# Early activation-table warm-up on the scalar engine, and loading the tensor engine's loop bounds one node tile ahead in the edge-counting block

A Trainium2 kernel in raw Bass, reviewed for correctness before it was run.

## The reference

~~~python
import numpy as np
import jax
import jax.numpy as jnp
def _softmax(x, axis=-1):
    return jax.nn.softmax(x, axis=axis)
def _gelu(x):
    return jax.nn.gelu(x, approximate=True)
def _silu(x):
    return jax.nn.silu(x)
def _sigmoid(x):
    return jax.nn.sigmoid(x)
def _layernorm(x, axis=-1, eps=1e-05):
    m = jnp.mean(x, axis=axis, keepdims=True)
    v = jnp.var(x, axis=axis, keepdims=True)
    return (x - m) / jnp.sqrt(v + eps)
def _scatter_add(tgt, idx, src, axis=0):
    return tgt.at[idx].add(src)
def _segment_sum(src, seg, n):
    return jax.ops.segment_sum(src, seg, n)
kernel_name = 'mk_gnn_ffn_d1_gnn_r8_d88586'
def setup_inputs(seed: int=0):
    np.random.seed(seed)
    _w = jnp.asarray
    def _rec_inputs():
        import jax
        import jax.numpy as jnp
        _gk = jax.random.key(seed)
        x = -6.415e-05 + 1 * jax.random.normal(jax.random.fold_in(_gk, 1), (1250, 512), jnp.float32)
        src = jax.random.randint(jax.random.fold_in(_gk, 2), (20000,), 0, 1250, jnp.int32)
        dst = jax.random.randint(jax.random.fold_in(_gk, 3), (20000,), 0, 1250, jnp.int32)
        _o = jnp.argsort(dst, stable=True)
        src = src[_o]
        dst = dst[_o]
        return (x, src, dst)
    x, src, dst = _rec_inputs()
    def _L0_gnn_setup():
        import jax, jax.numpy as jnp
        import numpy as np
        D = 512
        H = 8
        DH = D // H
        F = 256
        L = 2
        N = 2500
        E = 40000
        EPS = 1e-05
        def _xavier(key, shape):
            fan_out, fan_in = (shape[-2], shape[-1])
            lim = float(np.sqrt(6.0 / (fan_in + fan_out)))
            return jax.random.uniform(key, shape, jnp.float32, -lim, lim)
        def _batchnorm(x, g, b):
            mu = jnp.mean(x, axis=0)
            var = jnp.mean(jnp.square(x - mu), axis=0)
            return (x - mu) * jax.lax.rsqrt(var + EPS) * g + b
        def _layernorm(x, g, b):
            mu = jnp.mean(x, axis=-1, keepdims=True)
            var = jnp.mean(jnp.square(x - mu), axis=-1, keepdims=True)
            return (x - mu) * jax.lax.rsqrt(var + EPS) * g + b
        key = jax.random.key(seed)
        ks = jax.random.split(key, 12)
        src = jax.random.normal(ks[0], (N, D), jnp.float32)
        edge_index = jax.random.randint(ks[1], (2, E), 0, N)
        return {'src': src, 'edge_index': edge_index, 'Wq': _xavier(ks[2], (L, D, D)), 'bq': jnp.zeros((L, D), jnp.float32), 'Wk': _xavier(ks[3], (L, D, D)), 'Wv': _xavier(ks[4], (L, D, D)), 'Wo': _xavier(ks[5], (L, D, D)), 'bo': jnp.zeros((L, D), jnp.float32), 'W1': _xavier(ks[6], (L, F, D)), 'b1': jnp.zeros((L, F), jnp.float32), 'W2': _xavier(ks[7], (L, D, F)), 'b2': jnp.zeros((L, D), jnp.float32), 'g1': jnp.ones((L, D), jnp.float32), 'beta1': jnp.zeros((L, D), jnp.float32), 'g2': jnp.ones((L, D), jnp.float32), 'beta2': jnp.zeros((L, D), jnp.float32), 'ln_g': jnp.ones((D,), jnp.float32), 'ln_b': jnp.zeros((D,), jnp.float32)}
    _L0_gnn_all = _L0_gnn_setup()
    _L0_gnn_in = {k: v for k, v in _L0_gnn_all.items() if k in ('Wq', 'bq', 'Wk', 'Wv', 'Wo', 'bo', 'W1', 'b1', 'W2', 'b2', 'g1', 'beta1', 'g2', 'beta2', 'ln_g', 'ln_b')}
    del _L0_gnn_all
    def _L0_ffn_setup():
        import jax, jax.numpy as jnp
        import numpy as np
        MARK_AX = 0
        OP_AND = 1
        OP_OR = 2
        OP_XOR = 3
        ALU_LO = 16
        ALU_HI = 32
        AX_CARRY_LO = 48
        AX_CARRY_HI = 64
        OUTPUT_LO = 80
        OUTPUT_HI = 96
        NIB_A = 0
        NIB_B = 1
        OP_START = 16
        RESULT = 64
        GE_DIM = 160
        N_ROWS = 8
        B, S, D = (8, 512, 512)
        def _decode_nibble(x_bd, start):
            bits = x_bd[..., start:start + 16] > 0.5
            return jnp.argmax(bits, axis=-1).astype(x_bd.dtype)
        def _mlp2(x, w1, b1, w2, b2):
            h = jax.nn.relu(jnp.einsum('bsrd,de->bsre', x, w1) + b1)
            return jnp.einsum('bsrd,de->bsre', h, w2) + b2
        def _forward(x_bd, and_w1, and_b1, and_w2, and_b2, or_w1, or_b1, or_w2, or_b2, xor_w1, xor_b1, xor_w2, xor_b2):
            a_lo = _decode_nibble(x_bd, ALU_LO)
            a_hi = _decode_nibble(x_bd, ALU_HI)
            b_lo = _decode_nibble(x_bd, AX_CARRY_LO)
            b_hi = _decode_nibble(x_bd, AX_CARRY_HI)
            Bsz, Ssz, _ = x_bd.shape
            x_ge = jnp.zeros((Bsz, Ssz, N_ROWS, GE_DIM), x_bd.dtype)
            x_ge = x_ge.at[..., 0, NIB_A].set(a_lo).at[..., 1, NIB_A].set(a_hi)
            x_ge = x_ge.at[..., 0, NIB_B].set(b_lo).at[..., 1, NIB_B].set(b_hi)
            x_ge = x_ge.at[..., :, OP_START + 28].set(x_bd[..., OP_OR, None])
            x_ge = x_ge.at[..., :, OP_START + 29].set(x_bd[..., OP_XOR, None])
            x_ge = x_ge.at[..., :, OP_START + 30].set(x_bd[..., OP_AND, None])
            y_and = _mlp2(x_ge, and_w1, and_b1, and_w2, and_b2)
            y_or = _mlp2(x_ge, or_w1, or_b1, or_w2, or_b2)
            y_xor = _mlp2(x_ge, xor_w1, xor_b1, xor_w2, xor_b2)
            is_and = x_bd[..., OP_AND] > 0.5
            is_or = x_bd[..., OP_OR] > 0.5
            is_xor = x_bd[..., OP_XOR] > 0.5
            sel = jnp.where(is_and[..., None, None], y_and, jnp.where(is_or[..., None, None], y_or, y_xor))
            active = (x_bd[..., MARK_AX] >= 0.5) & (is_and | is_or | is_xor)
            res_lo = jnp.clip(jnp.round(sel[..., 0, RESULT]), 0, 15).astype(jnp.int32)
            res_hi = jnp.clip(jnp.round(sel[..., 1, RESULT]), 0, 15).astype(jnp.int32)
            amask = active.astype(x_bd.dtype)[..., None]
            add_lo = 2.0 * jax.nn.one_hot(res_lo, 16, dtype=x_bd.dtype) * amask
            add_hi = 2.0 * jax.nn.one_hot(res_hi, 16, dtype=x_bd.dtype) * amask
            out = x_bd.at[..., OUTPUT_LO:OUTPUT_LO + 16].add(add_lo)
            out = out.at[..., OUTPUT_HI:OUTPUT_HI + 16].add(add_hi)
            return out
        key = jax.random.key(seed)
        ks = jax.random.split(key, 7)
        inp = {'x_bd': jax.random.uniform(ks[0], (B, S, D), dtype=jnp.float32)}
        for i, op in enumerate(['and', 'or', 'xor']):
            inp[op + '_w1'] = jax.random.normal(ks[1 + 2 * i], (GE_DIM, GE_DIM), jnp.float32) * 0.08
            inp[op + '_b1'] = jnp.zeros((GE_DIM,), jnp.float32)
            inp[op + '_w2'] = jax.random.normal(ks[2 + 2 * i], (GE_DIM, GE_DIM), jnp.float32) * 0.08
            inp[op + '_b2'] = jnp.zeros((GE_DIM,), jnp.float32)
        return inp
    _L0_ffn_all = _L0_ffn_setup()
    _L0_ffn_in = {k: v for k, v in _L0_ffn_all.items() if k in ('and_w1', 'and_b1', 'and_w2', 'and_b2', 'or_w1', 'or_b1', 'or_w2', 'or_b2', 'xor_w1', 'xor_b1', 'xor_w2', 'xor_b2')}
    del _L0_ffn_all
    return {'x': x, 'src': src, 'dst': dst, 'L0_gnn_Wq': _L0_gnn_in['Wq'], 'L0_gnn_bq': _L0_gnn_in['bq'], 'L0_gnn_Wk': _L0_gnn_in['Wk'], 'L0_gnn_Wv': _L0_gnn_in['Wv'], 'L0_gnn_Wo': _L0_gnn_in['Wo'], 'L0_gnn_bo': _L0_gnn_in['bo'], 'L0_gnn_W1': _L0_gnn_in['W1'], 'L0_gnn_b1': _L0_gnn_in['b1'], 'L0_gnn_W2': _L0_gnn_in['W2'], 'L0_gnn_b2': _L0_gnn_in['b2'], 'L0_gnn_g1': _L0_gnn_in['g1'], 'L0_gnn_beta1': _L0_gnn_in['beta1'], 'L0_gnn_g2': _L0_gnn_in['g2'], 'L0_gnn_beta2': _L0_gnn_in['beta2'], 'L0_gnn_ln_g': _L0_gnn_in['ln_g'], 'L0_gnn_ln_b': _L0_gnn_in['ln_b'], 'L0_ffn_and_w1': _L0_ffn_in['and_w1'], 'L0_ffn_and_b1': _L0_ffn_in['and_b1'], 'L0_ffn_and_w2': _L0_ffn_in['and_w2'], 'L0_ffn_and_b2': _L0_ffn_in['and_b2'], 'L0_ffn_or_w1': _L0_ffn_in['or_w1'], 'L0_ffn_or_b1': _L0_ffn_in['or_b1'], 'L0_ffn_or_w2': _L0_ffn_in['or_w2'], 'L0_ffn_or_b2': _L0_ffn_in['or_b2'], 'L0_ffn_xor_w1': _L0_ffn_in['xor_w1'], 'L0_ffn_xor_b1': _L0_ffn_in['xor_b1'], 'L0_ffn_xor_w2': _L0_ffn_in['xor_w2'], 'L0_ffn_xor_b2': _L0_ffn_in['xor_b2']}
def reference(x, src, dst, L0_gnn_Wq, L0_gnn_bq, L0_gnn_Wk, L0_gnn_Wv, L0_gnn_Wo, L0_gnn_bo, L0_gnn_W1, L0_gnn_b1, L0_gnn_W2, L0_gnn_b2, L0_gnn_g1, L0_gnn_beta1, L0_gnn_g2, L0_gnn_beta2, L0_gnn_ln_g, L0_gnn_ln_b, L0_ffn_and_w1, L0_ffn_and_b1, L0_ffn_and_w2, L0_ffn_and_b2, L0_ffn_or_w1, L0_ffn_or_b1, L0_ffn_or_w2, L0_ffn_or_b2, L0_ffn_xor_w1, L0_ffn_xor_b1, L0_ffn_xor_w2, L0_ffn_xor_b2):
    import jax
    import jax.numpy as jnp
    def _L0_gnn_ref(src, edge_index, Wq, bq, Wk, Wv, Wo, bo, W1, b1, W2, b2, g1, beta1, g2, beta2, ln_g, ln_b):
        import jax, jax.numpy as jnp
        import numpy as np
        D = 512
        H = 8
        DH = D // H
        F = 256
        L = 2
        N = 2500
        E = 40000
        EPS = 1e-05
        def _xavier(key, shape):
            fan_out, fan_in = (shape[-2], shape[-1])
            lim = float(np.sqrt(6.0 / (fan_in + fan_out)))
            return jax.random.uniform(key, shape, jnp.float32, -lim, lim)
        def _batchnorm(x, g, b):
            mu = jnp.mean(x, axis=0)
            var = jnp.mean(jnp.square(x - mu), axis=0)
            return (x - mu) * jax.lax.rsqrt(var + EPS) * g + b
        def _layernorm(x, g, b):
            mu = jnp.mean(x, axis=-1, keepdims=True)
            var = jnp.mean(jnp.square(x - mu), axis=-1, keepdims=True)
            return (x - mu) * jax.lax.rsqrt(var + EPS) * g + b
        n = src.shape[0]
        scaling = float(DH) ** (-0.5)
        tgt = edge_index[1]
        srcidx = edge_index[0]
        x = src
        for l in range(L):
            q = ((x @ Wq[l].T + bq[l]) * scaling).reshape(n, H, DH)
            k = (x @ Wk[l].T).reshape(n, H, DH)
            v = (x @ Wv[l].T).reshape(n, H, DH)
            scores = jnp.einsum('ehd,ehd->eh', q[tgt], k[srcidx])
            m = jax.ops.segment_max(scores, tgt, num_segments=n)
            p = jnp.exp(scores - m[tgt])
            s = jax.ops.segment_sum(p, tgt, num_segments=n)
            w = p / (s[tgt] + 1e-16)
            agg = jax.ops.segment_sum(w[:, :, None] * v[srcidx], tgt, num_segments=n)
            attn = agg.reshape(n, D) @ Wo[l].T + bo[l]
            x = _batchnorm(x + attn, g1[l], beta1[l])
            ff = jax.nn.relu(x @ W1[l].T + b1[l]) @ W2[l].T + b2[l]
            x = _batchnorm(x + ff, g2[l], beta2[l])
        return _layernorm(x, ln_g, ln_b)
    def _L0_ffn_ref(x_bd, and_w1, and_b1, and_w2, and_b2, or_w1, or_b1, or_w2, or_b2, xor_w1, xor_b1, xor_w2, xor_b2):
        import jax, jax.numpy as jnp
        import numpy as np
        MARK_AX = 0
        OP_AND = 1
        OP_OR = 2
        OP_XOR = 3
        ALU_LO = 16
        ALU_HI = 32
        AX_CARRY_LO = 48
        AX_CARRY_HI = 64
        OUTPUT_LO = 80
        OUTPUT_HI = 96
        NIB_A = 0
        NIB_B = 1
        OP_START = 16
        RESULT = 64
        GE_DIM = 160
        N_ROWS = 8
        B, S, D = (8, 512, 512)
        def _decode_nibble(x_bd, start):
            bits = x_bd[..., start:start + 16] > 0.5
            return jnp.argmax(bits, axis=-1).astype(x_bd.dtype)
        def _mlp2(x, w1, b1, w2, b2):
            h = jax.nn.relu(jnp.einsum('bsrd,de->bsre', x, w1) + b1)
            return jnp.einsum('bsrd,de->bsre', h, w2) + b2
        def _forward(x_bd, and_w1, and_b1, and_w2, and_b2, or_w1, or_b1, or_w2, or_b2, xor_w1, xor_b1, xor_w2, xor_b2):
            a_lo = _decode_nibble(x_bd, ALU_LO)
            a_hi = _decode_nibble(x_bd, ALU_HI)
            b_lo = _decode_nibble(x_bd, AX_CARRY_LO)
            b_hi = _decode_nibble(x_bd, AX_CARRY_HI)
            Bsz, Ssz, _ = x_bd.shape
            x_ge = jnp.zeros((Bsz, Ssz, N_ROWS, GE_DIM), x_bd.dtype)
            x_ge = x_ge.at[..., 0, NIB_A].set(a_lo).at[..., 1, NIB_A].set(a_hi)
            x_ge = x_ge.at[..., 0, NIB_B].set(b_lo).at[..., 1, NIB_B].set(b_hi)
            x_ge = x_ge.at[..., :, OP_START + 28].set(x_bd[..., OP_OR, None])
            x_ge = x_ge.at[..., :, OP_START + 29].set(x_bd[..., OP_XOR, None])
            x_ge = x_ge.at[..., :, OP_START + 30].set(x_bd[..., OP_AND, None])
            y_and = _mlp2(x_ge, and_w1, and_b1, and_w2, and_b2)
            y_or = _mlp2(x_ge, or_w1, or_b1, or_w2, or_b2)
            y_xor = _mlp2(x_ge, xor_w1, xor_b1, xor_w2, xor_b2)
            is_and = x_bd[..., OP_AND] > 0.5
            is_or = x_bd[..., OP_OR] > 0.5
            is_xor = x_bd[..., OP_XOR] > 0.5
            sel = jnp.where(is_and[..., None, None], y_and, jnp.where(is_or[..., None, None], y_or, y_xor))
            active = (x_bd[..., MARK_AX] >= 0.5) & (is_and | is_or | is_xor)
            res_lo = jnp.clip(jnp.round(sel[..., 0, RESULT]), 0, 15).astype(jnp.int32)
            res_hi = jnp.clip(jnp.round(sel[..., 1, RESULT]), 0, 15).astype(jnp.int32)
            amask = active.astype(x_bd.dtype)[..., None]
            add_lo = 2.0 * jax.nn.one_hot(res_lo, 16, dtype=x_bd.dtype) * amask
            add_hi = 2.0 * jax.nn.one_hot(res_hi, 16, dtype=x_bd.dtype) * amask
            out = x_bd.at[..., OUTPUT_LO:OUTPUT_LO + 16].add(add_lo)
            out = out.at[..., OUTPUT_HI:OUTPUT_HI + 16].add(add_hi)
            return out
        return _forward(x_bd, and_w1, and_b1, and_w2, and_b2, or_w1, or_b1, or_w2, or_b2, xor_w1, xor_b1, xor_w2, xor_b2)
    edge_index = jnp.stack([src, dst])
    x = x + _L0_gnn_ref(_layernorm(x, axis=-1), edge_index, L0_gnn_Wq, L0_gnn_bq, L0_gnn_Wk, L0_gnn_Wv, L0_gnn_Wo, L0_gnn_bo, L0_gnn_W1, L0_gnn_b1, L0_gnn_W2, L0_gnn_b2, L0_gnn_g1, L0_gnn_beta1, L0_gnn_g2, L0_gnn_beta2, L0_gnn_ln_g, L0_gnn_ln_b)
    x = x + _L0_ffn_ref(_layernorm(x, axis=-1)[None], L0_ffn_and_w1, L0_ffn_and_b1, L0_ffn_and_w2, L0_ffn_and_b2, L0_ffn_or_w1, L0_ffn_or_b1, L0_ffn_or_w2, L0_ffn_or_b2, L0_ffn_xor_w1, L0_ffn_xor_b1, L0_ffn_xor_w2, L0_ffn_xor_b2)[0]
    return x
_drawn_inputs = setup_inputs
def setup_inputs(seed=0):
    import zlib
    import numpy as np
    out = dict(_drawn_inputs(seed))
    spreads = {'L0_gnn_bq': (0.0, 0.289),
     'L0_gnn_bo': (0.0, 2.0),
     'L0_gnn_b1': (0.0, 0.1),
     'L0_gnn_b2': (0.0, 2.0),
     'L0_gnn_g1': (1.0, 0.2),
     'L0_gnn_beta1': (0.0, 0.1),
     'L0_gnn_g2': (1.0, 0.2),
     'L0_gnn_beta2': (0.0, 0.1),
     'L0_gnn_ln_g': (1.0, 0.2),
     'L0_gnn_ln_b': (0.0, 0.1),
     'L0_ffn_and_b1': (0.0, 2.0),
     'L0_ffn_and_b2': (0.0, 2.0),
     'L0_ffn_or_b1': (0.0, 2.0),
     'L0_ffn_or_b2': (0.0, 2.0),
     'L0_ffn_xor_b1': (0.0, 2.0),
     'L0_ffn_xor_b2': (0.0, 0.1)}
    factors = {'L0_ffn_and_w1': 145.389,
     'L0_ffn_and_w2': 154.751,
     'L0_ffn_or_w1': 200.0,
     'L0_ffn_or_w2': 200.0,
     'L0_ffn_xor_w2': 200.0,
     'L0_ffn_xor_w1': 63.906}
    for name, (base, spread) in spreads.items():
        noise = np.random.default_rng([zlib.crc32(name.encode()), seed]).standard_normal(out[name].shape)
        drawn = base * np.exp(spread * noise) if base else spread * noise
        out[name] = jnp.asarray(drawn.astype(out[name].dtype))
    for name, factor in factors.items():
        out[name] = (out[name] * factor).astype(out[name].dtype)
    return out
~~~

## The kernel before

This version passed the check below.

Parts that the change does not touch are left out, as marked.

~~~python
import concourse.bass as bass
from concourse import mybir
from concourse.alu_op_type import AluOpType as ALU
from contextlib import ExitStack
import numpy as np
F32 = mybir.dt.float32
F32R = mybir.dt.float32r
BF16 = mybir.dt.bfloat16
F16 = mybir.dt.float16
I32 = mybir.dt.int32
ACT = mybir.ActivationFunctionType
AX = mybir.AxisListType
ds = bass.ds
N, D, H, F, LAYERS, E = 1250, 512, 8, 256, 2, 20000
DH = D // H
EPS = 1e-5
P = 128
NT = 125
TILES = N // NT
DC = D // P
FC = F // P
CHUNKS = [(0, 418), (418, 416), (834, 416)]
EDGE_TILES = E // NT
STEP = 3
STEPS = 3
RING = STEPS * STEP
GROUP = 2
GN = GROUP * NT
GROUPS = TILES // GROUP
PAIRS = H // 2
NO_EDGE = 1e30
FLOOR = -1e20
GE, ROWS_GE = 160, (0, 1, 44, 45, 46)
RESULT = 64
OPS = ("and", "or", "xor")
ROUND = 2.0 ** 23
PARTS_X = (slice(0, 6), slice(6, TILES))
LOADS_X = tuple(slice(i, i + 2) for i in range(0, TILES, 2))
SPREAD = (slice(0, 120), slice(120, NT))
def gnn_ffn(nc, x, src, dst, gnn, ffn, out):
    ctx = ExitStack()
    with ctx:
        def sem(name):
            return ctx.enter_context(nc.semaphore(name))
# ... lines 45 to 60 left out
        pb = ctx.enter_context(nc.psum_tensor("banks", [P, 8, 512], F32))
# ... lines 62 to 76 left out
        bias_d = nc.dram_tensor("edge_bias", [N, N], F32, kind="Internal").ap()
        v_d = nc.dram_tensor("values", [N, D], F32, kind="Internal").ap()
        res_d = nc.dram_tensor("residual", [P, DC, N], F32, kind="Internal").ap()
        shifted_d = nc.dram_tensor("shifted", [N, D], F32, kind="Internal").ap()
# ... lines 81 to 99 left out
        EROWS = EDGE_TILES // 2
# ... lines 101 to 157 left out
        def shift(ops, tiles):
            rows = xs[:, tiles, :]
            every = shift_all[:, :].rearrange("p (a d) -> p a d", a=1).to_broadcast([NT, tiles.stop - tiles.start, D])
            return ops.tensor_tensor(rows, rows, every, ALU.add)
        def spans_of(engine, j, n=1):
            _, values = nc.values_load_multi_w_load_instructions(
                table[0:1, ds(j, n), :].rearrange("p j a -> p (j a)"), engines=[engine.engine], min_val=0, max_val=TILES * EDGE_TILES)
# ... lines 165 to 167 left out
        WT_AT = (("RL", 16384), ("RL", 0), ("RP", 0))
# ... lines 169 to 219 left out
        V_JOBS, Q_JOBS, K_JOBS = [("v", i) for i in range(TILES)], products("q", range(DC)), products("k", range(DC))
        Q_FIRST = [("q", c, n) for n in range(3) for c in range(DC)]
        JOBS = (turns("wq") + Q_FIRST[:10] + turns("wv") + Q_FIRST[10:] + V_JOBS + turns("wk") + K_JOBS,
                K_JOBS[0:8] + turns("wv") + K_JOBS[8:] + V_JOBS[0:6] + turns("wq") + V_JOBS[6:] + Q_JOBS)
        RING_OF = (dict(wq=0, wv=1, wk=2), dict(wk=1, wv=0, wq=2))
        BANKS = ((3, 3, 6, 7, 3, 4, 5, 3, 6, 7, 3, 6) + tuple((4, 5, 7, 3, 6)[i % 5] for i in range(len(JOBS[0]) - 11)),
                 tuple((t + 2) % 8 for t in range(len(JOBS[1]) + 1)))
        K_WAVE = 8
        SPLIT = ("wk", "wq", "wv", "k")
        GAP_TURNS = {0: (0, 1), 1: (2,), 2: (3,), 3: (4,)}
        GAP_REDUCES = {1: (0, 1), 2: (2,), 3: (3,), 4: (4,)}
        GAP_ENDS = (1, 4, 7, 11, 18, 22, 25, 28, 34, len(JOBS[0]))
        LOWER_FIRST = {2: 1, 5: 2, 6: 2, 8: 3, 12: 4}
        TURN_AFTER = {3: (2, 3), 4: (5, 6)}
# ... lines 234 to 243 left out
        def bank_freed(engine, layer, t):
            if JOBS[layer][t][0] in SPLIT:
                engine.wait_ge(proj["done"], split_count(layer, t + 1))
            else:
                engine.wait_ge(proj["copied"], copy_count(layer, t + 1))
        def project(pe, layer, t):
# ... lines 250 to 260 left out
            else:
# ... lines 262 to 265 left out
                for s, (i, w, h) in enumerate(steps):
                    if sum(job[1:]) == 0 and s % len(terms) == 0:
                        pe.wait_ge(proj["done"], split_count(layer, jobs.index(("w" + kind, i)) + 1))
                    edge = dict(start=s == 0, stop=s == len(steps) - 1)
                    if kind == "v":
# ... lines 271 to 301 left out
        def reduced(dve, layer, t):
# ... lines 303 to 314 left out
            else:
                r = RING_OF[layer][job[0]]
                op = nc.vector.tensor_tensor(wt_lo[r][:, job[1], :], bank, f32(wt_hi[r][:, job[1], :]), ALU.subtract)
            op.then_inc(proj["done"], 1)
        def scaled_bias(dve):
            dve.wait_ge(proj["vec"], 128)
# ... lines 321 to 327 left out
        def k_stacked(sp, layer, c):
            sp.wait_ge(proj["done"], split_count(layer, JOBS[layer].index(("k", c, 2)) + 1))
            for half in range(2):
                own, other = slice(half * DH, half * DH + DH), slice((1 - half) * DH, (1 - half) * DH + DH)
                cols = slice((2 * c + half) * N, (2 * c + half + 1) * N)
                sp.dma_start(f32(k_stack[other, cols]), f32(k_lo[c % 2][own, :])).then_inc(k_stored[c % 2], 16)
        V_PARTS = (slice(0, 3), slice(3, TILES))
# ... lines 335 to 352 left out
        PASSES = PAIRS * GROUPS
        UNITS = 4 * PASSES
        PARTS = ((0, 4), (4, 2), (6, 4))
        T_LAG, PV_LAG, LEAD = 3, 7, 1
        PV_BATCHES = {0: range(0, 2 * TILES)}
        SLOTS = 4 * (PASSES - 1) + PV_LAG + max(PV_BATCHES) + 1
# ... lines 359 to 390 left out
        ROWS = 2 * TILES
        NF = len(ROWS_GE) + 1
        OP_FEATS = len(OPS) * NF
        FK = 4 * OP_FEATS
        UNIT = GE + 1
        HALF = GE + 2
        SPANS = (range(0, 6), range(6, TILES))
        EARLY = (4, 0, 5, 1, 6, 2, 3)
        TURNED = EARLY + (7, 8, 9)
        LN_BANK = (0, 1, 2, 3, 4, 5, 6, 4, 5, 6)
        MOMENTS_DVE = ((4, 5, 6), (7, 8))
        MOMENTS_ACT = ((0, 1, 2, 3), (9,))
        OWN = slice(4, 9)
        GAINED = (4, 5, 6, 7, 8, 0, 1, 2, 3, 9)
        FOUR = 4
        HID_BANKS = 6
        Y_POOL = (6, 7, 8, 9)
        Y_GROUPS = ((0, 3), (3, 6), (6, 8), (8, TILES))
# ... lines 409 to 440 left out
        nodes_steps = place("nodes_steps", [NT, TILES, 16], F32, "R8", 6912)
        fin = {k: sem("f_" + k) for k in ("x0", "x1", "gain", "cleared", "w", "w_split", "w_all", "consts", "factors", "t2_act", "t2_dve",
                                          "turned", "used", "first_sums", "first_mean", "squared", "asked", "root", "added", "squares", "scale",
                                          "y_act", "y_pool", "xl", "plain", "chosen", "feats", "ft", "ft_in", "hid", "w_sel", "sum",
# ... lines 445 to 449 left out
        with nc.Block(no_gpsimd_drain=True) as block:
# ... lines 451 to 508 left out
            def _(pool):
# ... lines 510 to 513 left out
                pool.wait_ge(turn["pool"], 2)
                nc.gpsimd.tensor_copy(ident_r[:, :], eye[:, :]).then_inc(consts, 1)
                nc.gpsimd.tensor_scalar(minus_ident[:, :], eye[:, :], -1.0, 1.0, ALU.mult, ALU.mult).then_inc(minus_ready, 1)
                nc.gpsimd.iota(tile_lo[:, :], [[NT, TILES]], base=0, channel_multiplier=0,
                               allow_small_or_imprecise_dtypes=True).then_inc(consts, 1)
                nc.gpsimd.iota(tile_hi[:, :], [[NT, TILES]], base=NT, channel_multiplier=0,
                               allow_small_or_imprecise_dtypes=True).then_inc(consts, 1)
                nc.gpsimd.iota(from_front[:, :], [[1, 2]], base=1, channel_multiplier=2,
                               allow_small_or_imprecise_dtypes=True).then_inc(consts, 1)
                nc.gpsimd.iota(from_back[:, :], [[-1, 2]], base=EDGE_TILES, channel_multiplier=-2,
                               allow_small_or_imprecise_dtypes=True).then_inc(consts, 1)
                nc.gpsimd.memset(e_col[:, :, :], -1.0).then_inc(consts, 1)
                nc.gpsimd.memset(span[:, 2, 0:1], 0.0).then_inc(consts, 1)
                nc.gpsimd.iota(iota[:, :], [[1, N]], base=0, channel_multiplier=0,
                               allow_small_or_imprecise_dtypes=True).then_inc(consts, 1)
                nc.gpsimd.memset(minus_one[:, :], -1.0).then_inc(consts, 1)
                nc.gpsimd.memset(one_row[:, :], 1.0).then_inc(consts, 1)
                nc.gpsimd.memset(zero_row[:, :], 0.0).then_inc(consts, 1)
                nc.gpsimd.memset(log_bias[:, :], 1.0).then_inc(consts, 1)
                nc.gpsimd.memset(peak[:, :, :], FLOOR).then_inc(consts, 1)
                link = linker(pool, span_summed)
                pool.wait_ge(table_ready, 1)
                for j in range(1, TILES):
                    link(nc.gpsimd.tensor_tensor(span[:, 2, j:j + 1], span[:, 2, j - 1:j], span[:, 1, j - 1:j], ALU.add))
                nc.gpsimd.tensor_copy(table[:, 1:TILES, :].rearrange("p j a -> p a j"), span[:, 0:3, 1:TILES]).then_inc(table_ready, 1)
                pool.wait_ge(ln_scale, 1)
                for jj in GAP_TURNS[0]:
# ... lines 541 to 548 left out
            def _(act):
# ... lines 550 to 554 left out
                    tiles = range(PARTS_X[k].start, PARTS_X[k].stop)
                    for i in tiles:
                        if i % 2 == 0:
                            act.wait_ge(x_in[i // 2], 32)
                        last = nc.scalar.activation(ln_scratch[:, i, 0:D], xs[:, i, :], ACT.Copy, accum_out=ln_sum[:, 0, i:i + 1])
                    last.then_inc(ln_moment, 1)
                    act.wait_ge(ln_moment, 3 * k + 1)
                    nc.scalar.activation(ln_sum[:, 1, PARTS_X[k]], ln_sum[:, 0, PARTS_X[k]], ACT.Copy, scale=-1.0 / D).then_inc(ln_moment, 1)
                    act.wait_ge(ln_moment, 3 * k + 2)
                    for i in tiles:
                        last = nc.scalar.activation(ln_scratch[:, i, D:2 * D], xs[:, i, :], ACT.Square, bias=ln_sum[:, 1, i:i + 1],
                                                    accum_out=ln_sum[:, 2, i:i + 1])
                    last.then_inc(ln_moment, 1)
                def root():
                    act.wait_ge(ln_asked, 1)
                    nc.scalar.activation(ln_w[:, 1, :], ln_w[:, 0, :], ACT.Sqrt).then_inc(ln_root, 1)
                def normed(jj):
                    for i in (2 * jj,) if jj in GAP_TURNS[0] else (2 * jj, 2 * jj + 1):
                        act.wait_ge(ln_scale, 1)
                        nc.scalar.activation(h_norm[:, i % 4, :], xs[:, i, :], ACT.Identity, scale=ln_w[:, 2, i:i + 1],
                                             bias=ln_w[:, 3, i:i + 1]).then_inc(h_ready, 1)
                def kept(jj):
                    for b in range(2):
                        act.wait_ge(h_turned, 2 * jj + b + 1)
                        nc.scalar.activation(chunks(h_hi, b, jj), turned(jj, b), ACT.Copy).then_inc(h_hi_ready, 1)
                        nc.scalar.activation(chunks(t2, b, jj), turned(jj, b), ACT.Copy).then_inc(h_kept, 1)
                def lower(jj):
                    for b in range(2):
                        act.wait_ge(h_reduced, 2 * jj + b + 1)
                        nc.scalar.activation(chunks(h_lo, b, jj), turned(jj, b), ACT.Copy).then_inc(h_split, 1)
                def surplus(j):
                    act.wait_ge(counts_ready, j + 1)
                    act.wait_ge(log_ready, j)
                    nc.scalar.activation(more[:, :], counts[:, 0:N], ACT.Relu).then_inc(more_ready, 1)
                def logs(j):
                    act.wait_ge(more_ready, j + 1)
                    if j >= 2:
                        act.wait_ge(bias_stored[j % 2], 32 * (j // 2))
                    nc.scalar.activation(bias_row[:, j % 2, :], more[:, :], ACT.Ln, bias=log_bias[:, :]).then_inc(log_ready, 1)
                moments(0)
                moments(1)
                root()
                act.wait_ge(ln_root, 1)
                nc.scalar.activation(spare[:, :], ln_sum[:, 2, 0:1], ACT.Ln)
                act.wait_ge(consts, 12)
                for jj in GAP_TURNS[0]:
                    normed(jj)
                for j in range(TILES):
                    surplus(j)
                    for jj in GAP_REDUCES.get(j, ())[:-1]:
                        lower(jj)
                    logs(j)
                    for jj in GAP_REDUCES.get(j, ())[-1:]:
                        lower(jj)
                    for jj in GAP_TURNS.get(j, ()):
                        kept(jj)
                    for t in gap_jobs(j):
                        projected(act, 0, t)
                    for jj in GAP_TURNS.get(j + 1, ()):
                        normed(jj)
            @block.vector
            def _(dve):
                link = linker(dve, step0)
                dve.wait_ge(e_in, 32)
                nc.vector.tensor_copy(e_f[:, :, :], e_int[:, :, :]).then_inc(e_float, 1)
                dve.wait_ge(e_float, 1)
                dve.wait_ge(consts, 7)
                targets = e_f[:, 0, :].rearrange("p (a e) -> p a e", a=2)
                nc.vector.tensor_reduce(e_lim[:, 0, :], targets, AX.X, ALU.min)
                link(nc.vector.tensor_reduce(e_lim[:, 1, :], targets, AX.X, ALU.max))
                for i in range(2):
                    nc.vector.tensor_scalar(hits[:, 2, i, :], tile_hi[:, :], e_lim[:, 0, i:i + 1], None, ALU.is_gt)
                    last = nc.vector.tensor_scalar(hits[:, 3, i, :], tile_lo[:, :], e_lim[:, 1, i:i + 1], None, ALU.is_le)
                link(last)
                for i in range(2):
                    nc.vector.scalar_tensor_tensor(hits[:, 0, i, :], hits[:, 2, i, :], from_back[:, i:i + 1], hits[:, 3, i, :],
                                                   ALU.mult, ALU.mult)
                    last = nc.vector.scalar_tensor_tensor(hits[:, 1, i, :], hits[:, 2, i, :], from_front[:, i:i + 1], hits[:, 3, i, :],
                                                          ALU.mult, ALU.mult)
# ... lines 634 to 642 left out
                link(nc.vector.tensor_copy(ends[:, :, :, :], pb[0:1, 7, 256:256 + 4 * TILES].rearrange("p (a k j) -> p a k j", a=2, k=2)))
                link(nc.vector.tensor_tensor(span[:, 0:2, :], ends[:, :, 0, :], ends[:, :, 1, :], ALU.max))
                link(nc.vector.tensor_scalar(span[:, 0, :], span[:, 0, :], 1.0, -1.0, ALU.max, ALU.mult))
                nc.vector.scalar_tensor_tensor(span[:, 1, :], span[:, 1, :], float(EDGE_TILES), span[:, 0, :], ALU.subtract, ALU.subtract)
                link(nc.vector.tensor_scalar(span[:, 0, :], span[:, 0, :], float(EDGE_TILES), None, ALU.add))
                link(nc.vector.tensor_scalar(span[:, 1, :], span[:, 1, :], 1.0, RING / 2 - 0.5, ALU.max, ALU.add))
                link(nc.vector.tensor_scalar(span[:, 1, :], span[:, 1, :], 1.0 / RING, 8388608.0, ALU.mult, ALU.add))
                link(nc.vector.tensor_scalar(span[:, 1, :], span[:, 1, :], 8388608.0, 2.0, ALU.subtract, ALU.max))
                nc.vector.tensor_copy(table[:, 0:1, :].rearrange("p j a -> p a j"), span[:, 0:3, 0:1]).then_inc(table_ready, 1)
                def step(j, first, before, q, i):
                    hold(dve, "dve", onehot_used, RING * (before + q) + STEP * (i + 1))
                    ks, at_ = range(STEP * i, STEP * (i + 1)), first + RING * q + STEP * i
                    own = iota[:, j * NT:(j + 1) * NT].rearrange("p (a n) -> p a n", a=1)
                    targets = e_col[:, 0, ds(at_, STEP)].rearrange("p (k a) -> p k a", a=1)
                    nc.vector.tensor_tensor(onehot_dst[:, ks.start:ks.stop, 0:NT], own.to_broadcast([NT, STEP, NT]),
                                            targets.to_broadcast([NT, STEP, NT]), ALU.is_equal)
                    for k in ks:
                        op = nc.vector.tensor_scalar(onehot_src[:, k, :], iota[:, :], e_col[:, 1, ds(first + RING * q + k, 1)],
                                                     None, ALU.is_equal)
                    op.then_inc(onehots_ready, 1)
# ... lines 663 to 673 left out
                def reduces(j):
                    for t in gap_jobs(j):
                        if JOBS[0][t][0] in SPLIT:
                            reduced(dve, 0, t)
                dve.wait_ge(table_ready, 1)
                dve.wait_ge(consts, 8)
                for j in range(TILES):
                    if j == 1:
                        dve.wait_ge(table_ready, 2)
                    [(first, rounds, before)] = spans_of(dve, j)
                    for i in range(STEPS):
                        if j == 1 and i == 1:
                            combine(0)
                        step(j, first, before, 0, i)
                    if j > 1:
                        combine(j - 1)
                    if j:
                        reduces(j - 1)
                    if j == 1:
                        scaled_bias(dve)
                    if j in (3, 4):
                        dve.wait_ge(shift_in, 16)
                        dve.wait_ge(h_ready, TILES - len(GAP_TURNS[0]))
                        dve.wait_ge(h_pool, len(GAP_TURNS[0]))
                        shift(nc.vector, PARTS_X[4 - j]).then_inc(x_shifted, 1)
                    with dve.Fori(1, rounds) as q:
                        for i in range(STEPS):
                            step(j, first, before, q, i)
                    if j == 0:
                        variance()
                        scale()
                combine(TILES - 1)
                reduces(TILES - 1)
            @block.tensor
            def _(pe):
                pe.wait_ge(consts, 1)
                pe.wait_ge(e_float, 1)
                for a in range(2):
                    for k in range(2):
                        last = nc.tensor.transpose(pb[0:NT, 6, (2 * a + k) * EROWS:(2 * a + k + 1) * EROWS],
                                                   e_f[:, a, k * NT:(k + 1) * NT], ident[0:EROWS, 0:EROWS])
                last.then_inc(e_turned, 1)
                pe.wait_ge(hits_ready, 1)
                nc.tensor.transpose(pb[0:4 * TILES, 7, 0:EROWS], hits[:, 0:2, :, :].rearrange("p a k j -> p (a k j)"),
                                    ident[0:EROWS, 0:EROWS]).then_inc(hits_turned, 1)
                pe.wait_ge(reach_ready, 1)
                nc.tensor.matmul(pb[0:1, 7, 256:256 + 4 * TILES], reach[:, :], ident[0:4 * TILES, 0:4 * TILES],
                                 start=True, stop=True).then_inc(span_turned, 1)
                pe.wait_ge(table_ready, 1)
                pe.wait_ge(e_turned, 2)
                pe.wait_ge(consts, 12)
                pe.sem_inc(onehot_used, RING)
                pe.sem_inc(h_split, 4)
                pe.wait_ge(minus_ready, 1)
                def counting(j):
                    if j == 1:
                        pe.wait_ge(table_ready, 2)
                    [(first, rounds, before)] = spans_of(pe, j)
                    if j:
                        pe.wait_ge(bias_ready, j)
                    for s in range(0, N, 512):
                        w = min(512, N - s)
                        nc.tensor.matmul(counts[:, s:s + w], one_row[:, 0:NT], minus_one[:, 0:w], start=True, stop=True)
                    with pe.Fori(0, rounds) as q:
                        for k in range(RING):
                            if k % STEP == 0:
                                hold(pe, "pe", onehots_ready, STEPS * (before + q) + k // STEP + 1)
                            for s in range(0, N, 512):
                                w = min(512, N - s)
                                last = nc.tensor.matmul(counts[:, s:s + w], onehot_dst[:, k, 0:NT],
                                                        onehot_src[:, k, s:s + w], start=False, stop=True,
                                                        skip_group_check=True)
                            last.then_inc(onehot_used, 1)
                    nc.tensor.matmul(counts[:, 0:2], one_row[:, 0:NT], zero_row[:, 0:2], start=False, stop=True,
                                     skip_group_check=True).then_inc(counts_ready, 1)
                def turned(jj):
                    pe.wait_ge(h_split, 2 * jj + 2)
                    for t in TURN_AFTER.get(jj, ()):
                        bank_freed(pe, 0, t)
                    for i in range(2):
                        if jj in GAP_TURNS[0]:
                            pe.wait_ge(h_pool if i else h_ready, jj + 1)
                        else:
                            pe.wait_ge(h_ready, 2 * jj + i + 1 - len(GAP_TURNS[0]))
                        for c in range(DC):
                            n = 2 * (c % 2) + i
                            last = nc.tensor.matmul(pb[:, 4 + 2 * (jj % 2) + c // 2, n * NT:(n + 1) * NT],
                                                    h_norm[:, (2 * jj + i) % 4, c * P:(c + 1) * P],
                                                    ident[0:NT, 0:NT], start=n == 0, stop=True, skip_group_check=True)
                            if n == 3:
                                last.then_inc(h_turned, 1)
                def less_high(jj):
                    for b in range(2):
                        pe.wait_ge(h_kept, 2 * jj + b + 1)
                        for k in range(2):
                            last = nc.tensor.matmul(pb[:, 4 + 2 * (jj % 2) + b, k * 2 * NT:(k + 1) * 2 * NT], minus_ident[:, :],
                                                    h_hi[:, 2 * b + k, 2 * jj * NT:2 * (jj + 1) * NT], start=False, stop=True, skip_group_check=True)
                        last.then_inc(h_reduced, 1)
                for j in range(TILES):
                    counting(j)
                    for jj in GAP_REDUCES.get(j, ()):
                        less_high(jj)
                    for jj in GAP_TURNS.get(j, ()):
                        turned(jj)
                    for t in gap_jobs(j):
                        project(pe, 0, t)
                bank_freed(pe, 0, former(0, len(JOBS[0])))
                keep_clock(bank_of(0, len(JOBS[0])), 12)
        def final_out(sp):
            ov = out.rearrange("(t p) d -> p t d", p=NT)
            for t0, t1_ in Y_GROUPS:
                if t0 < Y_POOL[0]:
                    sp.wait_ge(fin["y_act"], t1_)
                else:
                    sp.wait_ge(fin["y_pool"], t1_ - Y_POOL[0])
                for rows in SPREAD:
                    for cols in (slice(0, 80), slice(112, D)):
                        sp.dma_start(ov[rows, t0:t1_, cols], y_out[rows, t0:t1_, cols]).then_inc(fin["stored"], 16)
            sp.wait_ge(fin["out"], 1)
            for rows in SPREAD:
                sp.dma_start(ov[rows, :, 80:112], y_out[rows, :, 80:112]).then_inc(fin["stored"], 16)
            sp.wait_ge(fin["stored"], 16 * (4 * len(Y_GROUPS) + 2))
        def final_gpsimd(pool):
            pool.wait_ge(oph["r_lo0"], 3)
            pool.wait_ge(oph["r_lo1"], 3)
            nc.gpsimd.iota(ramp[:, :, :], [[0, 4], [-1, 16]], base=16, channel_multiplier=0,
                           allow_small_or_imprecise_dtypes=True).then_inc(fin["consts"], 1)
            nc.gpsimd.iota(steps16[:, :], [[1, 16]], base=1, channel_multiplier=0,
                           allow_small_or_imprecise_dtypes=True).then_inc(fin["consts"], 1)
            nc.gpsimd.memset(f_raw[:, :, NF - 1:NF], 1.0).then_inc(fin["consts"], 1)
            link = linker(pool, fin["mask_step"])
            by_tile = chosen[:, :, :, :].rearrange("p (t r) k o -> p t (r k) o", r=2)
            def choose(k):
                tiles = part(k)
                n = tiles.stop - tiles.start
                first, second, third = (by_tile[:, tiles, :, o] for o in range(3))
                pool.wait_ge(fin["xl"], k + 1)
                nc.gpsimd.tensor_scalar(first, xl[:, tiles, 1:2].to_broadcast([NT, n, 4]), 0.5, None, ALU.is_gt)
                link(nc.gpsimd.tensor_scalar(flags[:, 0, tiles, :], xl[:, tiles, 2:3].to_broadcast([NT, n, 4]), 0.5, None, ALU.is_gt))
                link(nc.gpsimd.tensor_scalar(third, first, -1.0, 1.0, ALU.mult, ALU.add))
                link(nc.gpsimd.tensor_tensor(second, third, flags[:, 0, tiles, :], ALU.mult))
                nc.gpsimd.tensor_tensor(third, third, second, ALU.subtract).then_inc(fin["chosen"], 1)
# ... lines 816 to 840 left out
        def final_scalar(act):
            def root(norm, asked, tiles):
                act.wait_ge(fin["asked"], asked)
                nc.scalar.activation(f_w[:, norm, 1, tiles], f_w[:, norm, 0, tiles], ACT.Sqrt).then_inc(fin["root"], 1)
            done = 0
            for tiles in MOMENTS_ACT:
                for i in tiles:
                    act.wait_ge(fin["turned"], TURNED.index(i) + 1)
                    nc.scalar.activation(y_out[:, i, :], pb[0:NT, LN_BANK[i], :], ACT.Copy, accum_out=f_sum[:, 0, i:i + 1]).then_inc(fin["first_sums"], 1)
                done += len(tiles)
                own = slice(tiles[0], tiles[-1] + 1)
                act.wait_ge(fin["first_sums"], done)
                nc.scalar.activation(f_sum[:, 3, own], f_sum[:, 0, own], ACT.Copy, scale=-1.0 / D).then_inc(fin["first_mean"], len(tiles))
                act.wait_ge(fin["first_mean"], done)
                for i in tiles:
                    nc.scalar.activation(y_out[:, i, :], pb[0:NT, LN_BANK[i], :], ACT.Square, bias=f_sum[:, 3, i:i + 1],
# ... lines 857 to 941 left out
        def final_vector(dve):
# ... lines 943 to 963 left out
            nc.vector.tensor_scalar(f_w[:, 0, 0, OWN], f_mv[:, OWN, 1], EPS, None, ALU.add)
            first, last = MOMENTS_ACT
            for n, i in enumerate(first):
                dve.wait_ge(fin["squared"], n + 1)
                gained(i)
            nc.vector.tensor_scalar(f_w[:, 0, 0, 0:OWN.start], f_sum[:, 4, 0:OWN.start], 1.0 / D, EPS, ALU.mult, ALU.add)
            dve.wait_ge(fin["squared"], len(first) + len(last))
            nc.vector.tensor_scalar(f_w[:, 0, 0, OWN.stop:TILES], f_sum[:, 4, OWN.stop:TILES], 1.0 / D, EPS, ALU.mult, ALU.add).then_inc(fin["asked"], 1)
            for i in last:
# ... lines 973 to 1004 left out
            def inputs(k):
# ... lines 1006 to 1024 left out
                last.then_inc(fin["feats"], 1)
            dve.wait_ge(fin["consts"], 4)
            normed(0)
            inputs(0)
# ... lines 1029 to 1047 left out
        for layer in range(LAYERS):
# ... lines 1049 to 1256 left out
            with nc.Block(no_gpsimd_drain=True) as block:
# ... lines 1258 to 1311 left out
                def _(pool):
                    if last_layer:
                        nc.gpsimd.memset(w_in[:, :, :], 0.0)
                        nc.gpsimd.iota(order_in[:, :], [[0, len(OPS)]], base=0, channel_multiplier=1,
                                       allow_small_or_imprecise_dtypes=True).then_inc(fin["consts"], 1)
                        pool.wait_ge(fin["consts"], 1)
                        nc.gpsimd.tensor_scalar(w_in[:, :, GE:UNIT].rearrange("p o a -> p (o a)"), order_in[:, :], NF - 1.5, None, ALU.is_gt).then_inc(fin["cleared"], 1)
                    for c in range(DC - 1):
                        low(pool, nc.gpsimd, c, t1, h1_hi, h1_lo, "h1_hi", "h1_lo")
                    for n in range(3):
                        pool.wait_ge(oph["done"], ojobs.index(("f", 1, n)) + 1)
                        rectified_low(nc.gpsimd, 1, n)
                    if last_layer:
# ... lines 1325 to 1338 left out
                def _(pe):
                    for wave in waves:
                        first = ojobs.index(wave[0])
                        kind = wave[0][0]
                        if kind in ("wo", "w1", "w2", "wk"):
                            t, i, bank = first, wave[0][1], pb[:, first % 8, :]
                            if t >= 8:
                                pe.wait_ge(oph["done"], t - 7)
                            if i == 0:
                                pe.wait_ge(wk_in if kind == "wk" else oph[kind], 16)
# ... lines 1349 to 1359 left out
                        HH, LH, HL = (whi, hi), (wlo, hi), (whi, lo)
# ... lines 1361 to 1365 left out
                        for k in range(depth):
                            if kind == "o" and k == 0:
                                now = list(enumerate(wave, first))[:4]
                                for s, term in enumerate((HH, HL, LH)):
# ... lines 1370 to 1374 left out
                                    else:
                                        pe.wait_ge(oph["done"], 1)
                                    for t, job in now:
                                        if s == 0 and t >= 8:
                                            pe.wait_ge(oph["done"], t - 7)
                                        product(t, job, k, term, s == 0, False)
                                for t, job in list(enumerate(wave, first))[4:]:
                                    pe.wait_ge(oph["done"], t - 7)
                                    for s, term in enumerate((HH, HL, LH)):
                                        product(t, job, k, term, s == 0, False)
# ... lines 1385 to 1394 left out
                            if kind == "o":
                                pe.wait_ge(oph["a_lo"], k + 1)
                                pe.wait_ge(oph["done"], k + 1)
                            elif kind == "f" and k < DC - 1:
                                pe.wait_ge(oph["h1_lo"], k + 1)
                                pe.wait_ge(oph["done"], first_turned[-1] + 1)
                            for t, job in enumerate(wave, first):
                                _, c, n = job
                                if k == 0 and t >= 8:
                                    if ojobs[t - 8][0] == "g":
                                        pe.wait_ge(oph["g_done"], t - 7 - g_first)
                                    else:
                                        pe.wait_ge(oph["done"], t - 7)
                                s0, sn = CHUNKS[n]
                                if kind == "g" and k == 0:
# ... lines 1410 to 1425 left out
                    r = RING_OF[1]["wk"]
                    pe.wait_ge(oph["done"], turned_at[-1] + 1)
                    WHH, WLH, WHL = (wt_hi[r], h_hi), (wt_lo[r], h_hi), (wt_hi[r], h_lo)
                    def key_product(t, k, term, first_term, last_term):
# ... lines 1430 to 1461 left out
                def _(act):
# ... lines 1463 to 1466 left out
                    def root(k, c):
                        act.wait_ge(oph["asked"], k * DC + c + 1)
                        nc.scalar.activation(tiny[:, c, 1:2], tiny[:, c, 0:1], ACT.Sqrt).then_inc(oph["root"], 1)
                    def high(k, c, hi, t):
                        for i, cols in enumerate(pieces(c)):
# ... lines 1472 to 1518 left out
                def _(dve):
                    link = linker(dve, oph["step"])
                    def weights(t):
                        dve.wait_ge(oph["hi"], turned_at.index(t) + 1)
                        hi, lo = weight_part(*ojobs[t])
                        nc.vector.tensor_tensor(lo, pb[:, t % 8, :], f32(hi), ALU.subtract).then_inc(oph["done"], 1)
                    for c in range(DC):
                        dve.wait_ge(oph["a_hi"], c + 1)
# ... lines 1527 to 1538 left out
                    def summed(c, n):
                        t, (s0, sn) = ojobs.index(("o", c, n)), CHUNKS[n]
                        dve.wait_ge(oph["filled"], t + 1)
                        nc.vector.scalar_tensor_tensor(t1[:, c, s0:s0 + sn], pb[:, t % 8, 0:sn], vec[:, BO + c:BO + c + 1],
                                                       resid[:, c, s0:s0 + sn], ALU.add, ALU.add).then_inc(oph["done"], 1)
                    def summed_moments(c, n):
                        dve.wait_ge(oph["done"], ojobs.index(("o", c, n)) + 1)
                        chunk_moments(t1, c, n)
                    def factors(c, gain, beta):
# ... lines 1548 to 1586 left out
                    for t, job in enumerate(ojobs):
                        if job[0] == "f":
# ... lines 1589 to 1591 left out
                            nc.vector.tensor_scalar(r_full[:, c, s0:s0 + sn], pb[:, t % 8, 0:sn], vec[:, B1 + c:B1 + c + 1], 0.0,
                                                    ALU.add, ALU.max).then_inc(oph["done"], 1)
                            if c == 0:
                                dve.wait_ge(oph["done"], t + 1)
                                rectified_low(nc.vector, 0, job[2])
                    for t in turned_at[DC + 4:]:
# ... lines 1598 to 1623 left out
GNN = ("Wq", "bq", "Wk", "Wv", "Wo", "bo", "W1", "b1", "W2", "b2", "g1", "beta1", "g2", "beta2", "ln_g", "ln_b")
def kernel(**inputs):
# ... lines 1626 to 1630 left out
    for name, value in inputs.items():
        a = np.ascontiguousarray(value)
        arrays["in_" + name] = a
        aps[name] = nc.dram_tensor("in_" + name, a.shape, mybir.dt.from_np(a.dtype), kind="ExternalInput").ap()
    out = nc.dram_tensor("out", (N, D), F32, kind="ExternalOutput").ap()
# ... lines 1636 to 1640 left out
~~~

## The change

The scalar engine runs a one-element Sqrt before the layernorm moments. The Sqrt table set is then loaded while inputs are still arriving, not between the moments and `root()`. On the tensor engine, the registers holding each node tile's loop bound and starting round are loaded right after the previous tile's counting loop. The load latency then falls under the gap matmuls and no longer stands in front of the next tile's counting.

~~~diff
--- before.py
+++ after.py
@@ -590,8 +590,10 @@
                     act.wait_ge(more_ready, j + 1)
                     if j >= 2:
                         act.wait_ge(bias_stored[j % 2], 32 * (j // 2))
                     nc.scalar.activation(bias_row[:, j % 2, :], more[:, :], ACT.Ln, bias=log_bias[:, :]).then_inc(log_ready, 1)
+                act.wait_ge(consts, 8)
+                nc.scalar.activation(spare[0:1, :], span[:, 2, 0:1], ACT.Sqrt)
                 moments(0)
                 moments(1)
                 root()
                 act.wait_ge(ln_root, 1)
@@ -724,12 +726,9 @@
                 pe.wait_ge(consts, 12)
                 pe.sem_inc(onehot_used, RING)
                 pe.sem_inc(h_split, 4)
                 pe.wait_ge(minus_ready, 1)
-                def counting(j):
-                    if j == 1:
-                        pe.wait_ge(table_ready, 2)
-                    [(first, rounds, before)] = spans_of(pe, j)
+                def counting(j, rounds, before):
                     if j:
                         pe.wait_ge(bias_ready, j)
                     for s in range(0, N, 512):
                         w = min(512, N - s)
@@ -768,10 +767,15 @@
                         for k in range(2):
                             last = nc.tensor.matmul(pb[:, 4 + 2 * (jj % 2) + b, k * 2 * NT:(k + 1) * 2 * NT], minus_ident[:, :],
                                                     h_hi[:, 2 * b + k, 2 * jj * NT:2 * (jj + 1) * NT], start=False, stop=True, skip_group_check=True)
                         last.then_inc(h_reduced, 1)
+                [(_, rounds, done)] = spans_of(pe, 0)
                 for j in range(TILES):
-                    counting(j)
+                    counting(j, rounds, done)
+                    if j == 0:
+                        pe.wait_ge(table_ready, 2)
+                    if j + 1 < TILES:
+                        [(_, rounds, done)] = spans_of(pe, j + 1)
                     for jj in GAP_REDUCES.get(j, ()):
                         less_high(jj)
                     for jj in GAP_TURNS.get(j, ()):
                         turned(jj)
~~~

## The check

The check is the build for the chip, then a run in the instruction-level simulator with its race detector on. The run must end, and the outputs must be finite and agree with the reference within bounds. The ways it can end:

A. it passes
B. a data race: two accesses to the same memory (SBUF, PSUM or DRAM) that nothing orders, a PSUM bank conflict among them
C. a semaphore race: a wait that different increments can meet, or an increment or clear that is not ordered with a wait and can change what the wait sees
D. deadlock or hang: instructions wait on each other for ever, whether the build finds the cycle, the simulator stops, or the run times out
E. NaN or inf turns up in an output or on the way
F. wrong values: finite, but they differ from the reference by more than the check allows
G. a read of memory that was never written or still holds another tile's data, or an access out of bounds
H. the build refuses the kernel: no space, an operand or instruction that the hardware rules do not allow, or a check of the builder such as low-precision accumulation
I. the chip stops the program with an error

## The review, before the run

**Input of the new Sqrt.** `span[:, 2, 0:1]` is written once, by `nc.gpsimd.memset(span[:, 2, 0:1], 0.0).then_inc(consts, 1)`.
- From the `ident_r` copy onward, the `consts` increments run: ident_r 1, tile_lo 2, tile_hi 3, from_front 4, from_back 5, e_col 6, span 7, iota 8, minus_one 9, one_row 10, zero_row 11, log_bias 12, peak 13.
- The older waits fit this count with no hidden earlier increment. Vector waits for 8 before using `iota`, and Scalar waits for 12 before using `log_bias`. So `act.wait_ge(consts, 8)` covers the memset with one to spare.
- Later Pool writes to row 2 start at column 1. Vector writes only rows 0 and 1. The copies into `table` only read. No later write to `span` meets this unsignalled read.
- The input is 0.0, so the root is finite.

**Output of the new Sqrt.** `spare[0:1, :]` is written again by the Ln dummy.
- Between the two stand the moments, `root()` and `act.wait_ge(ln_root, 1)`. The increment comes from a later instruction of the same in-order engine.
- The kernel already relies on this pattern: one `last.then_inc(ln_moment, 1)` covers a whole loop of activations. The write-after-write is therefore ordered.
- Shapes agree. `span` matches `ends`, which is read from `pb[0:1, ...]`, so both operands are [1, 1].
- The allocation of `spare` is not shown. If it shared bytes with something live at the start, the earlier write would matter. Its only visible use is as a dummy output.

**New wait on Scalar and deadlock.** Pool reaches the eighth `consts` increment after `pool.wait_ge(turn["pool"], 2)` and a run of iotas and memsets. None of these shows a wait on Scalar. The producers of `turn["pool"]` are hidden, but the name and place suggest Pool's own identity construction.

**Table loads on Tensor.**
- The load for tile 0 follows `pe.wait_ge(table_ready, 1)`, which Vector raises after writing `table[:, 0:1, :]`.
- Entries 1 to 9 are written by Pool, which raises the count to 2. The new code waits for 2 at `j == 0`, before `spans_of(pe, 1)`. Loads for tiles 2 to 9 come later in the same stream.
- Pool waits for `table_ready` 1 before it can add its own, so the two increments cannot swap.

**Moved wait and deadlock.** The wait for 2 now comes after counting(0) and before the tile-0 gap work. Pool's path to that increment needs `table_ready` 1, its own `span_summed` chain and nothing from the gap. It precedes `pool.wait_ge(ln_scale, 1)`, so no cycle forms.

**Trip values.**
- counting(0) gets tile 0's pair, and then tile 1's pair is loaded. At the end of trip j the names hold j+1, which trip j+1 passes in.
- At j = 9 the guard `j + 1 < TILES` skips the load, so there is no access to `table[10]`.
- The order inside the triple is unchanged: second is rounds, third is rounds before. `hold` therefore still waits for `STEPS * (before + q) + k // STEP + 1`.
- The body of `counting` does not use `first`, so dropping it is harmless. `_`, `rounds` and `done` are local and no nested function reads them.

**Registers.** Each load lies after the loop of tile j and before the loop of tile j+1, so no value has to survive another tile's loop. The pair loaded for tile j+1 is now live through the gap work. The gap work visible between them uses static indices and waits. A limit on registers is the only way this could upset the build.

**PSUM and numerics.** Bank order, start flags, `counts_ready`, `onehot_used` and the `bias_ready` wait are untouched. The new Sqrt feeds nothing, so the results should not change.

The place deserving least trust is the pair of hidden facts: where `spare` lives and how the longer-lived registers are allocated.

A 93%, B 2%, C 1%, D 1%, E 0.3%, F 0.7%, G 0.5%, H 1%, I 0.5%

Forecast: A

## The result

The version passed the check.

## An earlier try

An earlier version of this change was refused by the build:

~~~text
AssertionError: activation partition size mismatch: AP[0] has 125 partitions, AP[1] has 1 partitions
  line 1640, in kernel: gnn_ffn(nc, aps["x"], aps["src"], aps["dst"], {k: aps["L0_gnn_" + k] for k in GNN},
  line 548, in gnn_ffn: @block.scalar
  line 595, in _: nc.scalar.activation(spare[:, :], span[:, 2, 0:1], ACT.Sqrt)
~~~

From that version to this one:

~~~diff
--- before.py
+++ after.py
@@ -586,19 +586,19 @@
                     act.wait_ge(counts_ready, j + 1)
                     act.wait_ge(log_ready, j)
                     nc.scalar.activation(more[:, :], counts[:, 0:N], ACT.Relu).then_inc(more_ready, 1)
                 def logs(j):
                     act.wait_ge(more_ready, j + 1)
                     if j >= 2:
                         act.wait_ge(bias_stored[j % 2], 32 * (j // 2))
                     nc.scalar.activation(bias_row[:, j % 2, :], more[:, :], ACT.Ln, bias=log_bias[:, :]).then_inc(log_ready, 1)
                 act.wait_ge(consts, 8)
-                nc.scalar.activation(spare[:, :], span[:, 2, 0:1], ACT.Sqrt)
+                nc.scalar.activation(spare[0:1, :], span[:, 2, 0:1], ACT.Sqrt)
                 moments(0)
                 moments(1)
                 root()
                 act.wait_ge(ln_root, 1)
                 nc.scalar.activation(spare[:, :], ln_sum[:, 2, 0:1], ACT.Ln)
                 act.wait_ge(consts, 12)
                 for jj in GAP_TURNS[0]:
                     normed(jj)
                 for j in range(TILES):
~~~

## Which parts matter

Each of these was run through the same check:

- the change without its part at lines 594 to 594 (from `moments(0)`) of the kernel before: passed the check

## Why

**The result.** The changed kernel passed. A run without the new Sqrt also passed, so the Tensor engine's part passes the check without the Scalar engine's. The Sqrt part without the Tensor part was not run.

**Shapes of the warm-up.** The earlier try is the one shown failure. It wrote `spare[:, :]` from `span[:, 2, 0:1]`, and the build answered "AP[0] has 125 partitions, AP[1] has 1 partitions". `span` lives on one partition: it is filled from `ends`, which is copied out of `pb[0:1, 7, 256:256 + 4 * TILES]`. The present line writes `spare[0:1, :]`, so both sides have one partition.

**The input of the warm-up.** The value comes from `nc.gpsimd.memset(span[:, 2, 0:1], 0.0).then_inc(consts, 1)`. Counting from the `ident_r` copy as 1, this is the seventh increment and the `iota` fill the eighth. `act.wait_ge(consts, 8)` therefore stands one past the write it needs. A wait for 6 could have let the read meet an unwritten element (not run). Pool's later writes go to `span[:, 2, j:j + 1]` with j from 1, so they never touch column 0. The root of 0.0 is finite.

**The second write of `spare`.** The Ln writes the same element later on the same engine. Between the two, Scalar passes `act.wait_ge(ln_moment, 3 * k + 1)`, whose increment is attached to an activation issued after the Sqrt. The race detector accepted the pair.

**The loop bounds.** Vector writes `table[:, 0:1, :]` and raises `table_ready` to 1. Pool waits for that, writes `table[:, 1:TILES, :]` and raises it to 2. Tensor loads tile 0 after `pe.wait_ge(table_ready, 1)`. It now waits for 2 at the end of counting(0), before `spans_of(pe, j + 1)` first asks for tile 1. Dropping that wait would let the load of entry 1 run ahead of Pool's copy (not run).

**Which trip gets which values.** `counting(j, rounds, done)` takes the pair loaded before it, and the names are rebound only after its loop.
- On trip 0 it uses entry 0, then entry 1 is loaded.
- On trip 8 it uses entry 8, then entry 9 is loaded.
- On trip 9 the guard `if j + 1 < TILES` skips the load. Without the guard, the index would be 10 in a table used for entries 0 to 9 (not run).
- Had the load been placed before the call, tile j would have counted with tile j+1's rounds and starting round (not run).

**No cycle from the moved wait.** In Tensor's stream the wait for 2 follows counting(0) and precedes the gap work. In Pool's stream the copy that raises it precedes `pool.wait_ge(ln_scale, 1)`. After Pool's constants, the first 12 of which Tensor has already waited for at `pe.wait_ge(consts, 12)`, it waits for `table_ready` 1 and Pool's own chain of sums, not for Tensor's gap work.

**What the evidence does not settle.** No timing is shown, so neither saving is demonstrated. The allocation of `spare`, the producers of `turn["pool"]` and the end of `spans_of` lie in lines left out, and how its load call allocates registers is not shown. That the build and run accepted them is known only from the result.

## On a chip

The pass shows correct values, not that the early Sqrt moves a table load off the critical path. The Trainium skill, on its page "ScalarE: Activation LUTs", puts a switch of table set at about 2.66 µs and says a compiler pass places the loads. Nothing shown measures what the earlier load of the loop bounds saves.

## The review in hindsight

The forecast was right. The deciding steps were the count that makes the `span` memset the seventh `consts` increment under a wait for 8, and the trip table: "At the end of trip j the names hold j+1, which trip j+1 passes in", with the guard closing the last trip. The order of the two `table_ready` increments was closed from Pool's own wait.

The review also derived the single partition of `span` from `ends` and `pb[0:1, ...]`. That is the mismatch on which the earlier try was refused.

One small gap remains. "both operands are [1, 1]" gives the free width of `spare` without a line. The later `nc.scalar.activation(spare[:, :], ln_sum[:, 2, 0:1], ACT.Ln)` supports it, since its input has one column.

The unease about `spare` and the registers was fair, because neither allocation is shown, and it was kept at a low chance.

## What to carry to other kernels

When a dummy activation is added to warm up a table, compare the partition counts of its output and its input: the build refused 125 against 1 in the earlier try. Count the semaphore increments up to the write of its input, and find what separates its output from the next write of the same scratch. When a load of loop bounds is moved one trip ahead, write out which entry each trip uses, check the last trip's guard, and move the wait for the table's writer so that it still stands before the first load that needs it.
